# A change to a kernel

A Trainium2 kernel in raw Bass for eight cores. Each change is traced through the code before it is run; then its result is given, and at the end why.

## The inputs

From the reference program:

~~~python
kernel_name = 'mk_sandwich_d2_jaxref_1024_3e81e3'
~~~

The reference program's inputs, by name, type and shape, before any split over the cores:

~~~text
L0_attn_x: float32 [8, 4096, 1024]
L0_attn_gamma: float32 [1024]
L0_attn_w_qkv: float32 [3072, 1024]
L0_attn_w_out: float32 [1024, 1024]
L0_ffn_rhs: float32 [1024, 1024]
L1_attn_gamma: float32 [1024]
L1_attn_w_qkv: float32 [3072, 1024]
L1_attn_w_out: float32 [1024, 1024]
L1_ffn_qweights: int32 [6, 1024, 1024]
L1_ffn_scales: float32 [6, 1024, 64]
L1_ffn_biases: float32 [6, 1024]
L1_ffn_lora_a: float32 [6, 32, 1024]
L1_ffn_lora_b: float32 [6, 1024, 32]
L1_ffn_ln_gamma: float32 [3, 1024]
L1_ffn_ln_beta: float32 [3, 1024]
~~~

## The kernel

This version passes the check below. Parts that the changes do not touch are left out, as marked.

~~~python
import numpy as np
import ml_dtypes
import concourse.bass as bass
import concourse.mybir as mybir
from concourse.bass_utils import run_bass_kernel_spmd
F32 = mybir.dt.float32
BF16 = mybir.dt.bfloat16
I32 = mybir.dt.int32
AF = mybir.ActivationFunctionType
ALU = mybir.AluOpType
AX = mybir.AxisListType
BF = ml_dtypes.bfloat16
SEQ = 4096
D = 1024
NT = SEQ // 128
NQ = SEQ // 512
H = 8
DH = 128
NF = D // 128
SCALE_ATTN = float(DH) ** -0.5
C1 = float(np.sqrt(128.0))
MAGIC = 12582912.0
EPI_PART = 4
def _nop(e):
    return e.engine_nop() if hasattr(e, "engine_nop") else e.nop()
class Prog:
    ENGINES = ("sync", "vector", "scalar", "tensor", "gpsimd")
# ... lines 28 to 57 left out
    def sem(self, name):
        if name not in self.sems:
            self.sems[name] = self.nc.alloc_semaphore(name)
            self.counts[name] = 0
        return name
    def c(self, name):
        return self.counts.get(name, 0)
    def add(self, eng, fn, waits=(), inc=None, dma=False, chain=True):
        amt = 16 if dma else 1
        incs = inc if isinstance(inc, (list, tuple)) else ([inc] if inc else [])
        out = []
        for s in incs:
            self.sem(s)
            self.counts[s] += amt
            out.append((s, amt))
        ws = [(s, v) for (s, v) in waits if s is not None and v > 0]
        for s, _ in ws:
            self.sem(s)
        self.steps.append((eng, fn, ws, out[:1], dma, chain))
        for extra in out[1:]:
            self.steps.append((eng, _nop, [], [extra], False, True))
        return self.counts[incs[0]] if incs else 0
    def barrier(self):
        ws = [(s, self.c(s)) for s in self.counts if self.c(s) > 0]
        for eng in self.ENGINES:
            self.add(eng, _nop, waits=ws)
    def emit(self):
        steps = self.steps
        with self.nc.Block() as block:
            for eng_name in self.ENGINES:
                def mk(name):
                    def f(eng):
                        hw = {}
                        own = {}
                        for (e, fn, waits, incs, dma, chain) in steps:
                            if e != name:
                                continue
                            pend = []
                            if name != "tensor" and chain:
                                for (s, v) in own.items():
                                    if v > hw.get(s, 0):
                                        pend.append((s, v))
                                        hw[s] = v
                            for (s, v) in waits:
                                if v > hw.get(s, 0):
                                    pend.append((s, v))
                                    hw[s] = v
                            for (s, v) in pend[:-1]:
                                eng.wait_ge(self.sems[s], v)
                            inst = fn(eng)
                            if pend:
                                s, v = pend[-1]
                                inst._wait_ge(self.sems[s], v)
                            for (s, a) in incs:
                                inst.then_inc(self.sems[s], a)
                                if not dma:
                                    own[s] = own.get(s, 0) + a
                    return f
                getattr(block, eng_name)(mk(eng_name))
class Mem:
    def __init__(self, nc):
# ... lines 119 to 121 left out
        A = self._at
# ... lines 123 to 189 left out
        self.ps2 = [nc.alloc_psum_tensor(f"pp{i}", [128, 1024], F32) for i in range(4)]
# ... lines 191 to 193 left out
    def _at(self, name, shape, dtype, alias=None, sub=0):
        esize = {F32: 4, BF16: 2, I32: 4}[dtype]
        nbytes = int(np.prod(shape[1:])) * esize
        if alias is not None:
            off = self._offsets[alias] + sub
        else:
            off = self.off
            self.off += (nbytes + 31) & ~31
        t = self.nc.alloc_sbuf_tensor_at(name, shape, dtype, offset=off)
        self._offsets[name] = off
        return t
def col(M, i):
    return M.cols[:, i:i + 1]
def col2(M, i):
    return M.cols2[:, i:i + 1]
def emit_consts(p, M, io):
    nc = p.nc
    idb = nc.inline_tensor(np.eye(128, dtype=BF), "identb_c")
    p.add("sync", lambda e: e.dma_start(out=M.ident_bf[:], in_=idb.ap()),
          inc="dc", dma=True)
    p.add("vector", lambda e: e.memset(M.ones_col[:], 1.0), inc="vc")
    p.add("vector", lambda e: e.memset(M.onesK1[:], 1.0), inc="vc")
    p.add("vector", lambda e: e.memset(M.ones128[:], 1.0), inc="vc")
    p.add("vector", lambda e: e.memset(M.epscol[:], 1e-5), inc="vc")
    p.add("vector", lambda e: e.memset(M.eps11[:], 1e-5), inc="vc")
    for key, dst in (("gcols", M.gcol), ("lgcols", M.lgcol), ("lbcols", M.lbcol),
                     ("bcols", M.bcol)):
        if key in io:
            p.add("sync", lambda e, ap=io[key], dst=dst: e.dma_start(out=dst[:], in_=ap),
                  inc="dc", dma=True)
    p.dc = p.c("dc")
    p.vc = p.c("vc")
def engine_queues(p):
    def PE(fn, *waits, inc=False):
        p.add("tensor", fn, waits=[w for w in waits if w], inc="mm" if inc else None)
        return ("mm", p.c("mm"))
    def DV(fn, *waits):
        return ("ve", p.add("vector", fn, waits=[w for w in waits if w], inc="ve"))
    def AC(fn, *waits):
        return ("ae", p.add("scalar", fn, waits=[w for w in waits if w], inc="ae", chain=False))
    def GP(fn, *waits):
        return ("ge", p.add("gpsimd", fn, waits=[w for w in waits if w], inc="ge"))
    def DMA(out, in_, sem, *waits):
        v = p.add("sync", lambda e: e.dma_start(out=out, in_=in_),
                  waits=[w for w in waits if w], inc=sem, dma=True, chain=False)
        return (sem, v)
    return PE, DV, AC, GP, DMA
def rsqrt_eps(DV, var, y, vh, t, *waits):
    DV(lambda e: e.tensor_scalar(vh, var, 1e-5, -0.5, ALU.add, ALU.mult), *waits)
    DV(lambda e: e.tensor_scalar(y.bitcast(I32), vh.bitcast(I32), -0.5, 519526879.0,
                                 ALU.mult, ALU.add))
    for _ in range(3):
        DV(lambda e: e.scalar_tensor_tensor(t, y, y, vh, ALU.mult, ALU.mult))
        tok = DV(lambda e: e.tensor_scalar(y, t, 1.5, y, ALU.add, ALU.mult))
    return tok
def quantise_rhs(p, M, S, io, free):
    rhsT, rhs, rrow, rq = io["rhsT"], io["rhs"], io["rrow"], io["rq"]
    PE, DV, AC, GP, DMA = engine_queues(p)
    rb_free = None
    for o in range(NF):
        d = DMA(S.rb[:], rhsT[o * 128:(o + 1) * 128, :], "rb", rb_free, *free)
        yield
        rb_free = DV(lambda e, o=o: e.tensor_reduce(S.rmx[:, o:o + 1], S.rb[:], AX.X, ALU.max,
                                                    apply_absolute_value=True), d)
    DV(lambda e: e.tensor_scalar(S.rsc[:], S.rmx[:], 1e-12, 1.0 / 127.0, ALU.max, ALU.mult))
    d = DV(lambda e: e.reciprocal(S.rin[:], S.rsc[:]))
    for k, c in ((0, S.rsc), (1, S.rin)):
        st = ("rr", p.add("sync", lambda e, k=k, c=c: e.dma_start(
            out=rrow[k].rearrange("(o p) -> p o", p=128), in_=c[:], allow_slow_non_contiguous=True),
            waits=[d], inc="rr", dma=True, chain=False))
    yield
    ri_in = DMA(S.ri[:], rrow[1:2, :].broadcast_to([128, D]), "ri", st, *free)
    q_free = rb_free
    for j in range(NF):
# ... lines 268 to 276 left out
def fold_weights(p, M, S, io):
    qwT, scT, laN, lbT, wfold = (io[k] for k in ("qwT", "scT", "laN", "lbT", "wfold"))
    PE, DV, AC, GP, DMA = engine_queues(p)
    LORA = M.ps2[3]
# ... lines 281 to 283 left out
    def load_lora(i):
        lora_in[i] = [DMA(stg[k], src[i].rearrange("r (a b) -> r a b", b=256), f"fl{k}", stg_free)
                      for k, src in ((0, laN), (1, lbT))]
# ... lines 287 to 291 left out
    def load_q(n):
        i, j, s = n // NF, n % NF, n % 2
        q_in[n] = (DMA(S.fqi[:, s, :], qwT[i, j * 128:(j + 1) * 128, :], f"fq{s}", q_free[s]),
                   DMA(S.fsc[:, s, :], scT[i, 8 * j:8 * j + 8, :].unsqueeze(1).broadcast_to([8, 16, D]),
                       f"fs{s}", s_free[s]))
    def dequant(n):
        s = n % 2
        d1, d2 = q_in[n]
        qf = S.fqf[:, s, :]
        a = AC(lambda e: e.activation(qf, S.fqi[:, s, :], AF.Identity, bias=S.neg1[:],
                                      scale=1.0 / 7.5), d1, neg1_ok)
        s_free[s] = mul[n] = GP(lambda e: e.tensor_mul(qf, qf, S.fsc[:, s, :]), a, d2)
    def fold(n):
# ... lines 305 to 314 left out
        for hf in (0, 1):
            t = l_used = PE(lambda e, hf=hf: e.matmul(
                LORA[:, hf * 512:(hf + 1) * 512], S.fla[:, j * 128:(j + 1) * 128],
                S.flb[:, hf * 512:(hf + 1) * 512], start=True, stop=True, skip_group_check=True),
                *((lora_ok, lora_free) if hf == 0 else ()), inc=(hf == 1))
        if i % 2 == 0:
# ... lines 321 to 340 left out
def centre_biases(p, M, S, io, free):
    PE, DV, AC, GP, DMA = engine_queues(p)
    rb_free = None
    for i in range(3):
        d = DMA(S.rb[:], io["brow"][2 * i:2 * i + 1, :].broadcast_to([128, D]), "rb", rb_free, *free)
        yield
        rb_free = DV(lambda e: e.reduce_sum(S.fws[:, 0:1], S.rb[:], axis=AX.X), d)
        DV(lambda e: e.tensor_scalar(S.fws[:, 1:2], S.fws[:, 0:1], 1.0 / D, None, ALU.mult))
        DV(lambda e, i=i: e.tensor_scalar(M.bc[:, i, :], M.bcol[:, 2 * i, :], S.fws[:, 1:2], None,
                                          ALU.subtract), ("dc", p.dc))
class AttnMem:
    def __init__(self, nc, base):
# ... lines 353 to 355 left out
        def put(name, shape, dt, at=None):
            nonlocal off
            size = int(np.prod(shape[1:])) * {F32: 4, BF16: 2, I32: 4}[dt]
            o = off if at is None else at
            t = nc.alloc_sbuf_tensor_at("s_" + name, shape, dt, offset=o)
            if at is None:
                off += (size + 31) & ~31
            assert o + size <= self.end, (name, o + size, self.end)
            self.at[name] = o
            return t, o
# ... lines 366 to 403 left out
        self.q, _ = put("q", [128, 2, 8, 512], BF16, at=oxn)
        self.feat, _ = put("feat", [128, 2, 8, 512], BF16, at=owk)
        self.probs, _ = put("probs", [128, 4, 1024], BF16, at=oq)
        self.rb, _ = put("rb", [128, 1024], F32, at=owv + 8192)
        self.ri, _ = put("ri", [128, 1024], F32, at=owv + 12288)
        self.rq, _ = put("rq", [128, 512], BF16, at=owv + 10240)
        self.y, _ = put("y", [128, 2, 1024], F32, at=opr)
        self.rcp, _ = put("rcp", [128, 2, 512], F32, at=owv)
        self.hi, _ = put("hi", [128, 2, 512], BF16, at=owv + 4096)
        self.lo, _ = put("lo", [128, 2, 512], BF16, at=owv + 6144)
def emit_attn(p, M, S, io, layer, made=None, side=None, side_A=None):
    x_src, x_dst = io["x_src"], io["x_dst"]
    wqkvT, woutT, qspill = io["wqkvT"], io["woutT"], io["qspill"]
    gc = M.gcol[:, layer, :]
    PE, DV, AC, GP, DMA = engine_queues(p)
# ... lines 419 to 424 left out
    def load_x(t):
        b = t % 3
        x_in[t] = DMA(S.x[:, b, :], x_src[t * 128:(t + 1) * 128, :], f"sx{b}", x_free[b])
# ... lines 428 to 431 left out
    def prep_stats(t0):
# ... lines 433 to 440 left out
        a = AC(lambda e: e.activation(r8[:, 2:4], S.mv[:, :, 1], AF.Sqrt, bias=M.epscol[:]), d,
               ("vc", p.vc))
        DV(lambda e: e.reciprocal(y8[:, 0:2], r8[:, 2:4]), a)
        DV(lambda e: e.tensor_mul(r8[:, 0:2], r8[:, 0:2], y8[:, 0:2]))
        DV(lambda e: e.tensor_scalar(r8[:, 0:2], r8[:, 0:2], 32.0, 1e-12, ALU.mult, ALU.max))
        DV(lambda e: e.reciprocal(r8[:, 0:2], r8[:, 0:2]))
        DV(lambda e: e.scalar_tensor_tensor(cf[:, :, 1], r8[:, 0:2], 32.0, y8[:, 0:2], ALU.mult,
                                            ALU.mult))
# ... lines 449 to 458 left out
    def transposes(t):
        C, i, s = t // 4, t % 2, (t // 4) % 2
        for j in range(NF):
            tok = PE(lambda e, j=j, i=i: e.transpose(
                M.pb[i][:, j, :], S.prep[:, i, j * 128:(j + 1) * 128], M.ident_bf[:]),
                *((applied[t], pb_free[i], ("dc", p.dc)) if j == 0 else ()), inc=(j == NF - 1))
        prep_free[i] = tok
        ev = DV(lambda e, t=t, i=i, s=s: e.tensor_copy(
            S.xnT[:, s, :, (t % 4) * 128:(t % 4 + 1) * 128], M.pb[i][:]), tok, xnT_free[s])
        pb_free[i] = ev
        xn_ready[C] = ev
    w_in = {}
    def stage(m, fi):
        return S.wst[m * 8 + fi if m * 8 + fi < 20 else m * 8 + fi - 20]
    def load_w(m, off, tiles, *waits):
        for fi in tiles:
            w_in[m, fi] = DMA(stage(m, fi)[:], wqkvT[fi * 128:(fi + 1) * 128, off:off + D],
                              f"sw{m}{fi}", *waits)
    def cast_w(m, fi, eng):
# ... lines 478 to 482 left out
        elif eng == "a":
            tok = AC(lambda e: e.activation(wb[:, fi, :], src[:], AF.Copy, scale=g[:, fi:fi + 1]),
                     w_in[m, fi], gq_ok)
        else:
# ... lines 487 to 514 left out
    kv_last = None
    for C in range(NQ):
        s = C % 2
        xr = xn_ready.get(C)
# ... lines 519 to 521 left out
        def norm(i):
            nonlocal nn
            b = nn % 2
            mv = PE(lambda e, i=i, b=b: e.matmul(pf[4 + b], M.ones128[:], S.sq[:, i % 4, :],
                                                 start=True, stop=True, skip_group_check=True),
                    sq_tok[i], nrm_free[b], ("vc", p.vc), inc=True)
            sq_free[i % 4] = mv
            dst = S.kmax if i < 8 else S.qmax
            nrm_free[b] = DV(lambda e, i=i, b=b, C=C: e.reduce_max(
                dst[:, i % 8, C:C + 1], pf[4 + b], axis=AX.X), mv)
            nn += 1
        for g in range(24):
            b = ng % 4
            ng += 1
            wb, wt = ((S.wk, S.wq, S.wv)[g // 8], w_ok[g // 8].items())
            o = g % 8
            for fi in range(NF):
                if g < 16:
                    fn = lambda e, b=b, fi=fi, o=o, wb=wb, xn=xn: e.matmul(
                        pf[b], wb[:, fi, o * 128:(o + 1) * 128], xn[:, fi, :],
                        start=(fi == 0), stop=(fi == NF - 1))
                else:
                    tt, hf = o // 2, o % 2
                    fn = lambda e, b=b, fi=fi, tt=tt, hf=hf, xn=xn: e.matmul(
                        pf[b], xn[:, fi, tt * 128:(tt + 1) * 128],
                        S.wv[:, fi, hf * 512:(hf + 1) * 512],
                        start=(fi == 0), stop=(fi == NF - 1))
                tok = PE(fn, *((xr, grp_free[b], *wt) if fi == 0 else ()), inc=(fi == NF - 1))
            if g < 8:
                ev = AC(lambda e, o=o, b=b, C=C: e.activation(
                    S.kT[:, o, C * 512:(C + 1) * 512], pf[b], AF.Copy), tok, kt_free if C == NQ - 1 else None,
                    *(cast_all if C else ()))
                sq_tok[g] = GP(lambda e, o=o, C=C: e.tensor_mul(
                    S.sq[:, o % 4, :], S.kT[:, o, C * 512:(C + 1) * 512],
                    S.kT[:, o, C * 512:(C + 1) * 512]), ev, sq_free[g % 4])
                k_last = ev
            elif g < 16:
                ev = AC(lambda e, o=o, b=b: e.activation(S.qst[:, o, :], pf[b], AF.Copy),
                        tok, q_stored)
                sq_tok[g] = GP(lambda e, o=o: e.tensor_mul(
                    S.sq[:, o % 4, :], S.qst[:, o, :], S.qst[:, o, :]), ev, sq_free[g % 4])
                qe = ev
            else:
                ev = DV(lambda e, o=o, b=b, C=C: e.tensor_copy(
                    S.v[:, C * 4 + o // 2, (o % 2) * 512:(o % 2 + 1) * 512], pf[b]),
                    tok, *(cast_all if C else ()))
                v_last = ev
            grp_free[b] = ev
            if made is None and C == 0 and g < 16:
                cast_w(1 + g // 8, g % 8, "ag"[g % 2] if g < 8 else "vg"[g % 2])
                cast_all = [x for w in w_ok for x in w.items()]
            if g % 2 == 0 or g == 23:
                kt_free = next(extra, kt_free)
            if 3 <= g < 19:
                norm(g - 3)
            if g == 17:
                q_stored = DMA(qspill[C], S.qst[:], "sqs", qe, sq_tok[15])
                q_store[C] = q_stored
            if made is None and C + 1 < NQ:
                t = 4 * C + 4
                if g == 2:
                    prep_stats(t)
                elif g == 8:
                    transposes(t)
                elif g == 9:
                    transposes(t + 1)
                elif g == 10:
                    prep_stats(t + 2)
                elif g == 19:
                    transposes(t + 2)
                elif g == 20:
                    transposes(t + 3)
        xnT_free[s] = tok
    for _ in extra:
        pass
    if side_A:
        done = [(s, p.c(s)) for s in ("ve", "fo0", "fo1")]
        for eng in ("sync", "vector", "gpsimd"):
            p.add(eng, _nop, waits=done)
    A_mm = ("mm", p.c("mm"))
    sq_done = sq_tok[15]
    for C in range(1, NQ):
        DV(lambda e, C=C: e.tensor_max(S.kmax[:, :, C], S.kmax[:, :, C], S.kmax[:, :, C - 1]))
    DV(lambda e: e.tensor_scalar(S.negM[:], S.qmax[:], -0.5 * C1, None, ALU.mult))
    negM_ok = DV(lambda e: e.scalar_tensor_tensor(S.negM[:], S.kmax[:], -0.5 / C1, S.negM[:],
                                                  ALU.mult, ALU.add))
    q_in = {}
    q_free = [A_mm, A_mm]
    def load_q(qt):
        q_in[qt] = DMA(S.q[:, qt % 2, :, :], qspill[qt], f"sq{qt % 2}", q_free[qt % 2], q_store[qt])
    load_q(0)
    load_q(1)
    wo_in = [DMA(S.wost[fi][:], woutT[fi * 128:(fi + 1) * 128, :], f"sw0{fi}", A_mm)
             for fi in range(NF)]
    for fi in range(NF):
        for hf in (0, 1):
            DV(lambda e, fi=fi, hf=hf: e.bn_stats(
                S.bst[:, 0, hf, :], S.wost[fi][:, hf * 512:(hf + 1) * 512]), wo_in[fi])
        DV(lambda e: e.bn_aggr(S.mv[:, 0, :], S.bst[:, 0, :, :]))
        wo_ok = DV(lambda e, fi=fi: e.tensor_scalar(
            S.wo[:, fi, :], S.wost[fi][:], S.mv[:, 0, 0:1], None, ALU.subtract), A_mm)
    steps = [(qt, h, pr) for qt in range(NQ) for h in range(H) for pr in range(2 * qt + 2)]
    RS, MISC = pf[4], pf[5]
    PS = [M.ps2[0], M.ps2[1]]
    PO = [M.pb32[0][:], M.pb32[1][:]]
    st = {"rs": nrm_free[0], "misc": nrm_free[1]}
    s_free = [(grp_free[0], grp_free[1]), (grp_free[2], grp_free[3])]
    po_free = [pb_free[0], pb_free[1]]
    rcp_free = [None, None]
    hl_free = [None, None]
    probs_free = [q_stored, q_stored, q_stored, q_stored]
    feat_free = [wo_ok, wo_ok]
    y_free = [sq_done, sq_done]
    s_tok, last_S = {}, {}
    def pieces(qt, pr):
        if pr < 2 * qt:
            return [(2 * pr, 0, 0), (2 * pr + 1, 0, 512)]
        j = 2 * (pr - 2 * qt)
        return [(4 * qt + j, j * 128, 0), (4 * qt + j + 1, (j + 1) * 128, 512 - j * 128)]
    def width(qt, pr):
        return 1024 if pr < 2 * qt else (896 if pr == 2 * qt else 384)
    def emit_S(i):
        qt, h, pr = steps[i]
        b = i % 2
        for n, (kc, q0, c0) in enumerate(pieces(qt, pr)):
            s_tok[i] = PE(lambda e, kc=kc, q0=q0, c0=c0, b=b, h=h, qt=qt: e.matmul(
                PS[b][:, c0:c0 + 512 - q0], S.kT[:, h, kc * 128:(kc + 1) * 128],
                S.q[:, qt % 2, h, q0:512], start=True, stop=True, skip_group_check=True),
                *((q_in[qt], k_last, *s_free[b]) if n == 0 else ()), inc=(n == 1))
        last_S[qt] = s_tok[i]
    def emit_exp(i):
        qt, h, pr = steps[i]
        b, w, sl = i % 2, width(qt, pr), i % 4
        tok = AC(lambda e, b=b, w=w, sl=sl, h=h, qt=qt: e.activation(
            S.probs[:, sl, 0:w], PS[b][:, 0:w], AF.Exp, bias=S.negM[:, h, qt:qt + 1], scale=1.0),
            s_tok[i], negM_ok, probs_free[sl])
        s_free[b] = (tok,)
        if pr >= 2 * qt:
            step = 512 if pr == 2 * qt else 256
            view = S.probs[:, sl, 0:2 * step].rearrange("p (a b) -> p a b", b=step)[:, :, 0:128]
            tok = GP(lambda e, view=view: e.affine_select(
                view, view, [[0, 2], [1, 128]], ALU.is_ge, 0.0, base=0, channel_multiplier=-1), tok)
        return tok
    def emit_AV(i, ready):
        qt, h, pr = steps[i]
        po, sl = PO[h % 2], i % 4
        n = 2 * qt + 2
        for k, (kc, q0, c0) in enumerate(pieces(qt, pr)):
            first, last = (pr == 0 and k == 0), (pr == n - 1 and k == 1)
            tok = PE(lambda e, kc=kc, q0=q0, c0=c0, sl=sl, h=h, po=po, first=first, last=last: e.matmul(
                po[:, q0:512], S.v[:, kc, h * 128:(h + 1) * 128], S.probs[:, sl, c0:c0 + 512 - q0],
                start=first, stop=last, skip_group_check=True),
                *((ready, v_last, po_free[h % 2]) if k == 0 else ()), inc=last)
        return tok
    def emit_RS(i, toks):
        qt, h, pr = steps[i]
        for k, (kc, q0, c0) in enumerate(pieces(qt, pr - 1) + pieces(qt, pr)):
            sl = (i - 1 + k // 2) % 4
            if qt == 0:
                out, ones = RS[:, q0:512], M.ones128[:]
                first = k == 0
            else:
                out, ones = RS[32 * k:32 * k + 32, q0:512], M.ones128[:, 0:32]
                first = pr == 1
            tok = PE(lambda e, out=out, ones=ones, sl=sl, c0=c0, q0=q0, first=first, pr=pr, qt=qt: e.matmul(
                out, ones, S.probs[:, sl, c0:c0 + 512 - q0], start=first,
                stop=(pr == 2 * qt + 1), skip_group_check=True),
                *((st["rs"], *toks) if k == 0 else ()), inc=(k == 3))
        probs_free[(i - 1) % 4] = probs_free[i % 4] = tok
        return tok
    def head_end(qt, h, av, rs):
        k = h % 2
        hi, lo = S.hi[:, k, :], S.lo[:, k, :]
        DV(lambda e: e.tensor_copy(hi, RS), rs, hl_free[k], wo_ok)
        d = DV(lambda e: e.tensor_sub(lo, RS, hi))
        st["rs"] = d
        def later():
            w = S.sel[:, 1 if qt == 0 else 0, :]
            PE(lambda e: e.matmul(MISC, w, hi, start=True, stop=False, skip_group_check=True),
               d, st["misc"], sel_ok)
            t = PE(lambda e: e.matmul(MISC, w, lo, start=False, stop=True, skip_group_check=True),
                   inc=True)
            hl_free[k] = t
            r = DV(lambda e: e.reciprocal(S.rcp[:, k, :], MISC), t)
            st["misc"] = r
            f = DV(lambda e: e.tensor_mul(S.feat[:, qt % 2, h, :], PO[k], S.rcp[:, k, :]),
                   av, feat_free[qt % 2])
            po_free[k] = f
            st["feat", qt] = f
        return later
    xb_in, xb_free = {}, [A_mm, A_mm, A_mm]
    x_free_A = list(x_free)
    def load_xb(t):
        b = t % 3
        xb_in[t] = DMA(S.x[:, b, :], x_src[t * 128:(t + 1) * 128, :], f"sx{b}", xb_free[b], x_free_A[b])
    for t in range(3):
        load_xb(t)
    def out_group(qt, n):
        tt, hf = n // 2, n % 2
        t, ys = qt * 4 + tt, tt % 2
        for fi in range(NF):
            tok = PE(lambda e, fi=fi, tt=tt, hf=hf: e.matmul(
                MISC, S.feat[:, qt % 2, fi, tt * 128:(tt + 1) * 128],
                S.wo[:, fi, hf * 512:(hf + 1) * 512], start=(fi == 0), stop=(fi == NF - 1),
                skip_group_check=True),
                *((st["feat", qt], st["misc"], wo_ok) if fi == 0 else ()), inc=(fi == NF - 1))
        feat_free[qt % 2] = tok
        DV(lambda e: e.bn_stats(S.bst[:, 0, hf, :], MISC), tok)
        st["misc"] = DV(lambda e: e.tensor_copy(S.y[:, ys, hf * 512:(hf + 1) * 512], MISC), y_free[ys])
        if hf == 1:
            DV(lambda e: e.bn_aggr(S.mv[:, 0, :], S.bst[:, 0, :, :]))
            rsqrt_eps(DV, S.mv[:, 0, 1:2], S.y8[:, 0:1], S.t8[:, 0:1], S.t8[:, 1:2])
            b = t % 3
            r = DV(lambda e: e.scalar_tensor_tensor(
                S.x[:, b, :], S.y[:, ys, :], S.y8[:, 0:1], S.x[:, b, :], ALU.mult, ALU.add), xb_in[t])
            y_free[ys] = r
            xb_free[b] = DMA(x_dst[t * 128:(t + 1) * 128, :], S.x[:, b, :], f"so{b}", r)
            if t + 3 < NT:
                load_xb(t + 3)
    N = len(steps)
    more = side(p, M, S, io, (A_mm, wo_ok)) if side else iter(())
    emit_S(0)
    emit_S(1)
    ready = {}
    todo = []
    out_q = []
    for i in range(N):
        qt, h, pr = steps[i]
        ready[i] = emit_exp(i)
        if i + 2 < N:
            emit_S(i + 2)
        if pr == 0 and h == 0:
            if qt > 0 and qt + 1 < NQ:
                q_free[(qt + 1) % 2] = last_S[qt - 1]
                load_q(qt + 1)
        av = emit_AV(i, ready[i])
        if pr % 2 == 1:
            rs = emit_RS(i, [ready[i - 1], ready[i]])
        if pr == 2 * qt + 1:
            todo.append((i + 2, head_end(qt, h, av, rs)))
        while todo and todo[0][0] <= i:
            todo.pop(0)[1]()
            if h == 0 and qt > 0 and ("feat", qt - 1) in st and not out_q and pr <= 2:
                out_q = [(qt - 1, n) for n in range(8)]
        if i > 150 and i % 8 == 4:
            next(more, None)
        per = max(1, (2 * qt + 2) * H // 10)
        if out_q and (i % per == 0):
            out_group(*out_q.pop(0))
    for _, f in todo:
        f()
    for n in range(8):
        out_group(NQ - 1, n)
class MidMem:
    def __init__(self, nc, S):
        def put(name, shape, dt, at):
            return nc.alloc_sbuf_tensor_at("m_" + name, shape, dt, offset=at)
        k = S.at["kT"]
        self.x = put("x", [128, 10, 1024], F32, k)
        self.d = put("d", [128, 2, 1024], F32, k + 40960)
        self.y = put("y", [128, 2, 1024], F32, k + 49152)
        self.rs = put("rs", [128, 1024], F32, k + 57344)
        self.junk = put("junk", [128, 1024], BF16, k + 61440)
        small = k + 63488
        def col(name, shape, dt=F32):
            nonlocal small
            t = put(name, shape, dt, small)
            small += (int(np.prod(shape[1:])) * 4 + 31) & ~31
            assert small <= k + 65536
            return t
        self.bst, self.bs2 = col("bst", [128, 2, 6]), col("bs2", [128, 2, 6])
        self.mv, self.mv2 = col("mv", [128, 2, 2]), col("mv2", [128, 2, 2])
        self.amax, self.sd, self.rstd = [col(n, [128, 2]) for n in ("amax", "sd", "rstd")]
        self.ls, self.inv, self.eps = col("ls", [128, 2]), col("inv", [128, 2]), col("eps", [128, 3, 2])
        self.sum, self.ssq = col("sum", [128, 2, 2]), col("ssq", [128, 2])
        self.m1, self.v1, self.s1 = [col(n, [128, 2]) for n in ("m1", "v1", "s1")]
        self.r1, self.nb1 = col("r1", [128, 2]), col("nb1", [128, 2])
        self.sv, self.sve, self.l2 = [col(n, [128, 2]) for n in ("sv", "sve", "l2")]
        self.cf, self.nb = col("cf", [128, 2]), col("nb", [128, 2])
        self.q = put("q", [128, 4, 1024], BF16, S.at["v"])
        self.xn = [put(f"xn{C}", [128, 8, 512], BF16,
                       S.at["v"] + (C + 1) * 8192 if C < 7 else S.at["xnT"]) for C in range(NQ)]
        self.w = put("w", [128, 8, 1024], BF16, S.at["xnT"] + 8192)
        self.qT = put("qT", [128, 2, 8, 128], BF16, S.at["sq"])
def emit_mid(p, M, S, Z, io):
    x_src, x_dst, wqkvT = io["x_src"], io["x_dst"], io["wqkvT"]
    PE, DV, AC, GP, DMA = engine_queues(p)
    ident = M.ident_bf[:]
    TRQ = M.pb
    TRX = [b.bitcast(BF16).rearrange("p (a b) -> p a b", b=128) for b in M.pf[4:6]]
    NB = NT // 2
    F = {"x": [None] * 10, "xs": [None] * 10, "d": [None] * 2, "q": [None] * 4, "y": [None] * 2,
         "qT": [None] * 2, "trq": [None] * 2, "trx": [None] * 2, "ps": [None] * 2,
         "prep": [None] * 2, "st": [None] * 3}
    x_in, d_tok, q_tok, qT_tok, y_tok, x2_tok, xn_tok, rdy = {}, {}, {}, {}, {}, {}, {}, {}
    def X(t):
        return Z.x[:, t % 10, :]
    def load_x(t):
        x_in[t] = DMA(X(t), x_src[t * 128:(t + 1) * 128, :], f"mx{t % 10}", F["x"][t % 10],
                      F["xs"][t % 10])
    gc = M.gcol[:, 1, :]
    gq_ok = DV(lambda e: e.tensor_scalar(S.gq[:], gc, SCALE_ATTN, None, ALU.mult), ("dc", p.dc))
    wlist = [(m, fi) for m in range(3) for fi in range(NF)]
    w_in = {}
    def load_w(n):
        m, fi = wlist[n]
        off = (D, 0, 2 * D)[m]
        w_in[n] = DMA(S.x[:, n % 3, :], wqkvT[fi * 128:(fi + 1) * 128, off:off + D], f"sx{n % 3}",
                      F["st"][n % 3])
    def cast_w(n):
        m, fi = wlist[n]
        wb, g = ((S.wk, gc), (S.wq, S.gq[:]), (S.wv, gc))[m]
        F["st"][n % 3] = GP(lambda e: e.tensor_scalar(
            wb[:, fi, :], S.x[:, n % 3, :], g[:, fi:fi + 1], 0.0, ALU.mult, ALU.add),
            w_in[n], gq_ok)
        if n + 3 < 24:
            load_w(n + 3)
    def P1(n):
        for i in (0, 1):
            t = 2 * n + i
            for hf in (0, 1):
                DV(lambda e, t=t, hf=hf: e.bn_stats(Z.bst[:, hf, :], X(t)[:, hf * 512:hf * 512 + 512]),
                   x_in[t])
            a = DV(lambda e, i=i: e.bn_aggr(Z.mv[:, i, :], Z.bst[:]), rdy.get("d1"))
            d_tok[t] = AC(lambda e, t=t, i=i: e.activation(
                Z.d[:, t % 2, :], X(t), AF.Identity, bias=Z.mv[:, i, 0:1], scale=-1.0),
                a, F["d"][t % 2])
        rdy["sd"] = AC(lambda e: e.activation(Z.sd[:], Z.mv[:, :, 1], AF.Sqrt, bias=M.epscol[:]),
                       a, rdy.get("p2"), ("vc", p.vc))
        rdy["d1"] = rdy["sd"]
    def P2(n):
        for i in (0, 1):
            t = 2 * n + i
            DV(lambda e, t=t, i=i: e.tensor_reduce(Z.amax[:, i:i + 1], Z.d[:, t % 2, :], AX.X, ALU.max,
                                                   apply_absolute_value=True), d_tok[t])
    def P3(n):
        DV(lambda e: e.reciprocal(Z.rstd[:], Z.sd[:]), rdy["sd"])
        DV(lambda e: e.tensor_mul(Z.ls[:], Z.amax[:], Z.rstd[:]))
        DV(lambda e: e.tensor_scalar(Z.ls[:], Z.ls[:], 1e-12, 1.0 / 127.0, ALU.max, ALU.mult))
        DV(lambda e: e.reciprocal(Z.ls[:], Z.ls[:]))
        DV(lambda e: e.scalar_tensor_tensor(Z.inv[:], Z.ls[:], -1.0, Z.rstd[:], ALU.mult, ALU.mult))
        rdy["p2"] = DV(lambda e: e.scalar_tensor_tensor(Z.eps[:, n % 3, :], Z.ls[:], 1e-5, Z.ls[:],
                                                        ALU.mult, ALU.mult))
        for i in (0, 1):
            t = 2 * n + i
            r = DV(lambda e, t=t, i=i: e.tensor_scalar(
                Z.d[:, t % 2, :], Z.d[:, t % 2, :], Z.inv[:, i:i + 1], MAGIC, ALU.mult, ALU.add))
            q_tok[t] = F["d"][t % 2] = AC(lambda e, t=t: e.activation(
                Z.q[:, t % 4, :], Z.d[:, t % 2, :], AF.Copy, bias=-MAGIC), r, F["q"][t % 4])
    def Q(t):
        i = t % 2
        for j in range(NF):
            tok = PE(lambda e, j=j: e.transpose(TRQ[i][:, j, :], Z.q[:, t % 4, j * 128:(j + 1) * 128],
                                                ident),
                     *((q_tok[t], F["trq"][i], ("dc", p.dc)) if j == 0 else ()), inc=(j == NF - 1))
        F["q"][t % 4] = tok
        qT_tok[t] = F["trq"][i] = AC(lambda e: e.activation(Z.qT[:, i, :, :], TRQ[i], AF.Copy), tok,
                                     F["qT"][i])
    g_tok = {}
    def G(t):
        i = t % 2
        for hf in (0, 1):
            for j in range(NF):
                tok = PE(lambda e, j=j, hf=hf: e.matmul(
                    M.ps2[i][:, hf * 512:(hf + 1) * 512], Z.qT[:, i, j, :],
                    Z.w[:, j, hf * 512:(hf + 1) * 512], start=(j == 0), stop=(j == NF - 1)),
                    *((qT_tok[t], w_ok, F["ps"][i]) if j == 0 else ()), inc=(j == NF - 1))
        F["qT"][i] = g_tok[t] = tok
    def Y(t):
        i = t % 2
        y = F["ps"][i] = DV(lambda e: e.scalar_tensor_tensor(
            Z.y[:, i, :], M.ps2[i][:], 1.0, Z.rs[:], ALU.mult, ALU.mult,
            accum_out=Z.sum[:, 0, i:i + 1]), g_tok[t], rs_ok, F["y"][i])
        y_tok[t] = rdy["jk"] = AC(lambda e: e.activation(
            Z.junk[:], Z.y[:, i, :], AF.Square, accum_out=Z.ssq[:, i:i + 1]), y, rdy.get("e1"),
            rdy.get("jk"))
    def E1(n):
        DV(lambda e: e.tensor_scalar(Z.m1[:], Z.sum[:, 0, :], 1.0 / D, None, ALU.mult))
        DV(lambda e: e.tensor_mul(Z.v1[:], Z.m1[:], Z.m1[:]))
        DV(lambda e: e.scalar_tensor_tensor(Z.v1[:], Z.ssq[:], 1.0 / D, Z.v1[:], ALU.mult,
                                            ALU.subtract), y_tok[2 * n + 1])
        d = rdy["e1"] = DV(lambda e: e.tensor_add(Z.v1[:], Z.v1[:], Z.eps[:, n % 3, :]))
        rdy["s1"] = AC(lambda e: e.activation(Z.s1[:], Z.v1[:], AF.Sqrt), d)
    def E2(n):
        DV(lambda e: e.reciprocal(Z.r1[:], Z.s1[:]), rdy["s1"], rdy.get("z"))
        d = DV(lambda e: e.scalar_tensor_tensor(Z.nb1[:], Z.m1[:], -1.0, Z.r1[:], ALU.mult, ALU.mult))
        for i in (0, 1):
            t = 2 * n + i
            a = rdy["z"] = AC(lambda e, i=i: e.activation(
                Z.y[:, i, :], Z.y[:, i, :], AF.Identity, bias=Z.nb1[:, i:i + 1],
                scale=Z.r1[:, i:i + 1]), d)
            x2_tok[t] = F["y"][i] = GP(lambda e, t=t, i=i: e.tensor_add(X(t), X(t), Z.y[:, i, :]),
                                       a, d_tok[t])
            F["xs"][t % 10] = DMA(x_dst[t * 128:(t + 1) * 128, :], X(t), f"mo{t % 10}", x2_tok[t])
    def L1(n):
        for i in (0, 1):
            t = 2 * n + i
            for hf in (0, 1):
                DV(lambda e, t=t, hf=hf: e.bn_stats(Z.bs2[:, hf, :], X(t)[:, hf * 512:hf * 512 + 512]),
                   x2_tok[t])
            d = DV(lambda e, i=i: e.bn_aggr(Z.mv2[:, i, :], Z.bs2[:]), rdy.get("sv"))
        AC(lambda e: e.activation(Z.sv[:], Z.mv2[:, :, 1], AF.Sqrt), d, rdy.get("l1"))
        rdy["sv"] = AC(lambda e: e.activation(Z.sve[:], Z.mv2[:, :, 1], AF.Sqrt, bias=M.epscol[:]))
    def L2(n):
        DV(lambda e: e.reciprocal(Z.sve[:], Z.sve[:]), rdy["sv"])
        DV(lambda e: e.tensor_mul(Z.l2[:], Z.sv[:], Z.sve[:]))
        rdy["l1"] = DV(lambda e: e.tensor_scalar(Z.l2[:], Z.l2[:], 32.0, 1e-12, ALU.mult, ALU.max))
        DV(lambda e: e.reciprocal(Z.l2[:], Z.l2[:]))
        DV(lambda e: e.scalar_tensor_tensor(Z.cf[:], Z.l2[:], 32.0, Z.sve[:], ALU.mult, ALU.mult),
           rdy.get("xn"))
        d = rdy["l1"] = DV(lambda e: e.scalar_tensor_tensor(Z.nb[:], Z.mv2[:, :, 0], -1.0, Z.cf[:],
                                                            ALU.mult, ALU.mult))
        for i in (0, 1):
            t = 2 * n + i
            xn_tok[t] = F["x"][t % 10] = rdy["xn"] = AC(lambda e, t=t, i=i: e.activation(
                S.prep[:, i, :], X(t), AF.Identity, bias=Z.nb[:, i:i + 1], scale=Z.cf[:, i:i + 1]),
                d, F["prep"][i])
            if t + 10 < NT:
                load_x(t + 10)
    def T(t):
        i = t % 2
        for j in range(NF):
            tok = PE(lambda e, j=j: e.transpose(TRX[i][:, j, :], S.prep[:, i, j * 128:(j + 1) * 128],
                                                ident),
                     *((xn_tok[t], F["trx"][i], ("dc", p.dc)) if j == 0 else ()), inc=(j == NF - 1))
        F["prep"][i] = tok
        F["trx"][i] = AC(lambda e: e.activation(
            Z.xn[t // 4][:, :, t % 4 * 128:(t % 4 + 1) * 128], TRX[i], AF.Copy), tok)
    for t in range(4):
        load_x(t)
    w_ok = DMA(Z.w[:], io["rq"].rearrange("j p o -> p j o"), "mw")
    rs_ok = DMA(Z.rs[:], io["rrow"][0:1, :].broadcast_to([128, D]), "mr")
    for t in range(4, 10):
        load_x(t)
# ... lines 956 to 994 left out
        def put(name, shape, dt, at=None):
            nonlocal off
            size = int(np.prod(shape[1:])) * {F32: 4, BF16: 2, I32: 4}[dt]
            o = off if at is None else at
            t = nc.alloc_sbuf_tensor_at("f_" + name, shape, dt, offset=o)
            if at is None:
                off += (size + 31) & ~31
            assert o + size <= end, (name, o + size, end)
            return t, o
# ... lines 1004 to 1022 left out
def emit_f1(p, M, F, io):
    wfold, brow, x_src, x_dst = io["wfold"], io["brow"], io["x_src"], io["x_dst"]
    PE, DV, AC, GP, DMA = engine_queues(p)
    pf = M.pf
    ident = M.ident_bf[:]
    ST, TR = M.pb32[1], M.pb[0]
    S = {"h_free": [None] * 6, "prep_free": [None] * 4, "xp_free": [None] * 2, "tr_free": None,
# ... lines 1030 to 1036 left out
    def load_xp(t):
        b = t % 2
        xp_in[t] = DMA(F.xp[:, b, :], x_src[t * 128:(t + 1) * 128, :], f"fx{b}", S["xp_free"][b])
    def pro_stats(t):
# ... lines 1041 to 1049 left out
        prepped[t] = S["xp_free"][b] = AC(lambda e: e.activation(
            F.prep[:, k, :], xs, AF.Identity, bias=cf[:, 1:2], scale=cf[:, 0:1]), d,
            S["prep_free"][k])
        if t + 2 < NT:
            load_xp(t + 2)
    def pro_transpose(t):
        g, k = t // 4, t % 4
        for j in range(NF):
            tok = PE(lambda e, j=j: e.transpose(TR[:, j, :], F.prep[:, k, j * 128:(j + 1) * 128],
                                                ident),
                     *((prepped[t], S["tr_free"], ("dc", p.dc)) if j == 0 else ()),
                     inc=(j == NF - 1))
        S["prep_free"][k] = tok
        hb = h_buf[g]
        h_ready[g] = S["tr_free"] = AC(lambda e: e.activation(
            F.h[hb][:, :, t % 4 * 128:(t % 4 + 1) * 128], TR, AF.Copy), tok,
            S["h_free"][hb] if g > 5 else None)
    def bank():
        b = S["nm"] % 6
        S["nm"] += 1
        return b
    def stat(oc, sq):
        k, s = sq
        t = PE(lambda e: e.matmul(ST, M.ones128[:], F.sq[:, k, :], start=(oc == 0),
                                  stop=(oc == NF - 1), skip_group_check=True),
               s, *((S["st_free"], ("vc", p.vc)) if oc == 0 else ()), inc=True)
        S["sq_free"][k] = t
        return t
    def Y1(g, blk, hook):
        i, hb, yb = 2 * blk, h_buf[g], g % 4
        sqt = []
        for oc in range(NF):
            b = bank()
            for j in range(NF):
                tok = PE(lambda e, j=j, oc=oc, b=b: e.matmul(
                    pf[b], F.w[i][:, j, oc * 128:(oc + 1) * 128], F.h[hb][:, j, :],
                    start=(j == 0), stop=(j == NF - 1)),
# ... lines 1087 to 1092 left out
            S["nsq"] += 1
            sqt.append((k, GP(lambda e, oc=oc, k=k: e.tensor_mul(
                F.sq[:, k, :], F.yg[yb][:, oc, :], F.yg[yb][:, oc, :]), ev, S["sq_free"][k])))
            if oc >= 3:
# ... lines 1097 to 1099 left out
        k = g % 2
        rs = F.r[:, k, :]
        def norm():
            for o in range(NF - 3, NF):
                t = stat(o, sqt[o])
            S["st_free"] = a = AC(lambda e: e.activation(
                rs, ST, AF.Sqrt, bias=M.epscol[:], scale=1.0 / D), t, S["r_free"][k], ("vc", p.vc))
            DV(lambda e: e.reciprocal(rs, rs), a)
        def act(ocs):
            for oc in ocs:
                n = S["nu"] % 2
                S["nu"] += 1
                d = DV(lambda e, oc=oc, n=n: e.tensor_mul(F.u[:, n, :], F.yg[yb][:, oc, :], rs),
                       S["u_free"][n])
                g_ready[g] = S["u_free"][n] = AC(lambda e, oc=oc, n=n: e.activation(
                    F.yg[yb][:, oc, :], F.u[:, n, :], AF.Gelu, bias=M.lbcol[:, blk, oc:oc + 1],
                    scale=M.lgcol[:, blk, oc:oc + 1]), d, ("dc", p.dc))
            S["r_free"][k] = d
        return {1: [norm], 3: [lambda: act((0, 1))], 4: [lambda: act((2, 3))],
                5: [lambda: act((4, 5))], 6: [lambda: act((6, 7))]}
    def Y2(g, blk, hook):
        i, hb, yb = 2 * blk + 1, h_buf[g], g % 4
        for oc in range(NF):
            b = bank()
            for j in range(NF):
                tok = PE(lambda e, j=j, oc=oc, b=b: e.matmul(
                    pf[b], F.w[i][:, j, oc * 128:(oc + 1) * 128], F.yg[yb][:, j, :],
                    start=(j == 0), stop=(j == NF - 1)),
# ... lines 1128 to 1135 left out
    def load_xf(t):
        b = t % 2
        xf_in[t] = DMA(F.xf[:, b, :], x_src[t * 128:(t + 1) * 128, :], f"fr{b}", S["xf_free"][b])
    def Y2_last(g, hook):
        hb, yb = h_buf[g], g % 4
        def tile(tt):
# ... lines 1142 to 1144 left out
            for hf in (0, 1):
                b = bank()
                bs.append(b)
                for j in range(NF):
                    PE(lambda e, j=j, b=b, hf=hf: e.matmul(
                        pf[b], F.yg[yb][:, j, cols], F.w[5][:, j, hf * 512:(hf + 1) * 512],
                        start=(j == 0), stop=False, skip_group_check=True),
                        *((g_ready[g], w_ready[5], S["m_free"][b], h_ready[g]) if j == 0 else ()))
                PE(lambda e, b=b, hf=hf: e.matmul(
                    pf[b], F.s32[:], F.b5[:, hf * 512:(hf + 1) * 512], start=False, stop=False,
                    skip_group_check=True), b5_ok)
                for c in range(4):
                    tok = PE(lambda e, c=c, b=b, hf=hf: e.matmul(
                        pf[b][:, c * 128:(c + 1) * 128], F.h[hb][:, hf * 4 + c, cols], ident,
                        start=False, stop=(c == 3), skip_group_check=True), inc=(c == 3))
                DV(lambda e, b=b, hf=hf: e.bn_stats(F.bst[:, hf, :], pf[b]), tok)
                if hf == 0:
# ... lines 1162 to 1167 left out
            for hf, b in enumerate(bs):
                a = S["m_free"][b] = AC(lambda e, b=b, hf=hf: e.activation(
                    F.yf[:, k, hf * 512:(hf + 1) * 512], pf[b], AF.Identity, bias=rr[:, 1:2],
                    scale=rr[:, 0:1]), d, S["yf_free"][k], b5_ok)
            xb = t % 2
            o = S["yf_free"][k] = GP(lambda e: e.tensor_add(
# ... lines 1174 to 1185 left out
    def load_w(i):
        w_ready[i] = DMA(F.w[i][:], wfold[i], f"fw{i}")
# ... lines 1188 to 1190 left out
    def at(slot, fn):
        if slot < 0:
            fn()
        else:
            plan[slot // 8][slot % 8].append(fn)
    for t in range(4):
        pro_stats(t)
# ... lines 1198 to 1221 left out
        def hook(oc, u=u):
            for fn in plan[u][oc]:
                fn()
# ... lines 1225 to 1231 left out
def _new_prog():
    nc = bass.Bass("TRN2", target_bir_lowering=False, dynamic_dma_scratch_size=512)
    p = Prog(nc)
    p.probs_gate_g = [None, None]
    M = Mem(nc)
    return nc, p, M
def _finish(p):
    p.add("sync", _nop, waits=[(s, p.c(s)) for s in ("do0", "do1")])
    p.emit()
def build_fused_program():
    nc, p, M = _new_prog()
    S = AttnMem(nc, M._offsets["sqjunk"])
    x = nc.dram_tensor("x", [SEQ, D], F32, kind="ExternalInput").ap()
    out = nc.dram_tensor("out", [SEQ, D], F32, kind="ExternalOutput").ap()
    xbuf = nc.dram_tensor("xbuf", [SEQ, D], F32, kind="Internal").ap()
    wqkvT0 = nc.dram_tensor("wqkvT0", [D, 3 * D], F32, kind="ExternalInput").ap()
    woutT0 = nc.dram_tensor("woutT0", [D, D], F32, kind="ExternalInput").ap()
    wqkvT1 = nc.dram_tensor("wqkvT1", [D, 3 * D], F32, kind="ExternalInput").ap()
    woutT1 = nc.dram_tensor("woutT1", [D, D], F32, kind="ExternalInput").ap()
    gcols = nc.dram_tensor("gcols", [128, 2, 8], F32, kind="ExternalInput").ap()
    rhsT = nc.dram_tensor("rhsT", [D, D], F32, kind="ExternalInput").ap()
    qwT = nc.dram_tensor("qwT", [6, D, D], I32, kind="ExternalInput").ap()
    scT = nc.dram_tensor("scT", [6, 64, D], F32, kind="ExternalInput").ap()
    laN = nc.dram_tensor("laN", [6, 32, D], F32, kind="ExternalInput").ap()
    brow = nc.dram_tensor("brow", [6, D], F32, kind="ExternalInput").ap()
    lbT = nc.dram_tensor("lbT", [6, 32, D], F32, kind="ExternalInput").ap()
    lgcols = nc.dram_tensor("lgcols", [128, 3, 8], F32, kind="ExternalInput").ap()
    lbcols = nc.dram_tensor("lbcols", [128, 3, 8], F32, kind="ExternalInput").ap()
    bcols = nc.dram_tensor("bcols", [128, 6, 8], F32, kind="ExternalInput").ap()
    wfold = nc.dram_tensor("wfold", [6, 128, 8, D], BF16, kind="Internal").ap()
    rrow = nc.dram_tensor("rrow", [2, D], F32, kind="Internal").ap()
    rq = nc.dram_tensor("rq", [8, 128, D], BF16, kind="Internal").ap()
    rhs = nc.dram_tensor("rhs", [D, D], F32, kind="ExternalInput").ap()
    qspill = nc.dram_tensor("qspill", [NQ, 128, H, 512], BF16, kind="Internal").ap()
# ... lines 1266 to 1269 left out
    emit_attn(p, M, S, io, 0, side=quantise_rhs)
# ... lines 1271 to 1276 left out
    emit_attn(p, M, S, io, 1, made, side_A=fold_weights, side=centre_biases)
# ... lines 1278 to 1303 left out
def kernel(**inputs):
    ins = {k: np.asarray(v) for k, v in inputs.items()}
    w = _layout_weights(ins)
    xs = [np.ascontiguousarray(ins["L0_attn_x"][b]) for b in range(8)]
    cores = list(range(8))
    nc = build_fused_program()
    in_maps = [dict(w, x=xs[b]) for b in range(8)]
    res = run_bass_kernel_spmd(nc, in_maps, core_ids=cores)
    return np.stack([res.results[b]["out"] for b in range(8)], axis=0)
~~~

## The check

Each version is built for the chip and then run in the instruction-level simulator with its race detector on. The run must end, and the outputs must be finite and agree with the reference within bounds. A version can fail by a data race, a semaphore race, a deadlock, NaN or inf, wrong values, a read of memory that it has not written, or a refusal by the build. The simulator fills memory that was never written with NaN and refuses most reads of bytes that still belong to an earlier tile.

## Change 1, to the kernel above

~~~diff
--- before.py
+++ after.py
@@ -695,20 +695,24 @@
         DV(lambda e: e.tensor_copy(hi, RS), rs, hl_free[k], wo_ok)
         d = DV(lambda e: e.tensor_sub(lo, RS, hi))
         st["rs"] = d
-        def later():
+        def totals():
             w = S.sel[:, 1 if qt == 0 else 0, :]
             PE(lambda e: e.matmul(MISC, w, hi, start=True, stop=False, skip_group_check=True),
                d, st["misc"], sel_ok)
-            t = PE(lambda e: e.matmul(MISC, w, lo, start=False, stop=True, skip_group_check=True),
-                   inc=True)
-            hl_free[k] = t
-            r = DV(lambda e: e.reciprocal(S.rcp[:, k, :], MISC), t)
-            st["misc"] = r
+            st["tot", k] = hl_free[k] = PE(lambda e: e.matmul(
+                MISC, w, lo, start=False, stop=True, skip_group_check=True), inc=True)
+            st["misc"] = None
+        def divide():
+            l = st["misc"] = AC(lambda e: e.activation(S.rcp[:, k, :], MISC, AF.Ln), st["tot", k],
+                                po_free[k], A_mm)
+            r = AC(lambda e: e.activation(S.rcp[:, k, :], S.rcp[:, k, :], AF.Exp, scale=-1.0), l)
             f = DV(lambda e: e.tensor_mul(S.feat[:, qt % 2, h, :], PO[k], S.rcp[:, k, :]),
-                   av, feat_free[qt % 2])
+                   av, feat_free[qt % 2], r)
             po_free[k] = f
             st["feat", qt] = f
-        return later
+            if h == H - 1 and qt + 1 < NQ:
+                out_q.extend((qt, n) for n in range(8))
+        return totals, divide
     xb_in, xb_free = {}, [A_mm, A_mm, A_mm]
     x_free_A = list(x_free)
     def load_xb(t):
@@ -757,16 +761,16 @@
         av = emit_AV(i, ready[i])
         if pr % 2 == 1:
             rs = emit_RS(i, [ready[i - 1], ready[i]])
-        if pr == 2 * qt + 1:
-            todo.append((i + 2, head_end(qt, h, av, rs)))
         while todo and todo[0][0] <= i:
             todo.pop(0)[1]()
-            if h == 0 and qt > 0 and ("feat", qt - 1) in st and not out_q and pr <= 2:
-                out_q = [(qt - 1, n) for n in range(8)]
+        if pr == 2 * qt + 1:
+            totals, divide = head_end(qt, h, av, rs)
+            todo += [(i + 2, totals), (i + (2 if qt == 0 else 4), divide)]
+            todo.sort(key=lambda x: x[0])
         if i > 150 and i % 8 == 4:
             next(more, None)
         per = max(1, (2 * qt + 2) * H // 10)
-        if out_q and (i % per == 0):
+        if out_q and i % per == 0 and st["misc"]:
             out_group(*out_q.pop(0))
     for _, f in todo:
         f()
~~~

### Trace

1. The hunks in order.
   - `head_end`: `later` splits into `totals` (two PE matmuls into MISC = `pf[5]`, `st["tot", k]`, `st["misc"] = None`) and `divide`. In `divide`, ScalarE Ln reads MISC and writes `S.rcp[:, k]`, ScalarE Exp runs in place, and the DV multiply writes `S.feat[:, qt % 2, h]`. The DV reciprocal goes.
   - `divide` for h = 7 extends `out_q` with eight groups. The old refill at h == 0, pr <= 2 goes.
   - Main loop: the `todo` drain moves before the new `head_end`. `totals` is due at i+2, and `divide` at i+2 (qt = 0) or i+4, with a stable sort.
   - `out_group` is now issued only when `i % per == 0 and st["misc"]`.

2. Arithmetic: exp(-ln(s)) = 1/s for a positive softmax sum. ScalarE may read PSUM and write fp32 SBUF, so the operands are legal. The Trainium skill (ScalarE: Activation LUTs) allows exp an error of up to 400 ULP, which is small in fp32. The result itself is not in danger here.

3. Is `S.rcp` ordered? AC is built with `chain=False`, but Exp waits on `l`, so its read of the Ln output is ordered. Ln waits on `po_free[k]`, the multiply of head h-2 that last read this half. `A_mm` covers the wv bytes under it. The multiply waits on `r`. Closed.

4. Is MISC ordered? Ln waits `st["tot", k]`, the token of the lo matmul. The next MISC writer waits on `st["misc"] = l`. While it is None, could another `totals` or `out_group` be emitted without a wait? For qt = 1 a head is 4 steps: end e, totals e+2, divide e+4, next totals e+6. For qt = 0 totals and divide share step e+2. `out_group` is barred by the new test. Closed by `st["misc"]` in that test.

5. Is PO[k] protected? For qt = 1, a head ending at e has its divide at e+4, and the head with the same k starts at e+5. Within a step the AV comes before the drain, but e+4 < e+5. For qt = 0, the divide is at e+2 and the reuse at e+3. `po_free` is current in both cases.

6. Does feat stay intact until its eight groups are emitted? `feat[qt % 2]` is rewritten from the first divide of qt+2, with a wait on `feat_free[qt % 2]`, which holds only the latest group emitted so far. So all eight groups must be emitted before that divide. The blocked steps now matter, since each head blocks e+2 and e+3.

7. Step numbers: qt 0 is 0..15, qt 1 is 16..47, qt 2 is 48..95, qt 3 starts at 96. The divide of qt 0, h 7 comes at 17 and queues (0, 0..7). In qt 1, per = 32 // 10 = 3. Heads end at 19, 23, ..., 47, so the blocked steps are 21, 22, 25, 26, 29, 30, 33, 34, 37, 38, 41, 42, 45, 46, then 49, 50. Multiples of 3 from 18: 18 passes, 21 is blocked, 24 and 27 pass, 30 and 33 are blocked, 36 and 39 pass, 42 and 45 are blocked. Five groups go out, n = 0..4.

8. In qt 2, per = 48 // 10 = 4. Step 48 emits n = 5 and step 52 emits n = 6. Head 0 of qt 2 ends at 53, so `totals` is at 55 and 55, 56 are blocked. Step 56 is therefore lost. At 57 `divide` writes `S.feat[:, 0, 0]` for qt 2, waiting only for group n = 6. Group (0, 7) is emitted at 60 and reads `S.feat[:, 0, fi, 384:512]` for fi = 0..7, of which fi = 0 now holds qt 2's head.

9. Is that read a race or an ordered wrong read? At 60, `emit_AV` starts head 2 and puts `po_free[0]`, which is the multiply of step 57, on the PE queue before `out_group`. PE therefore reads after the write. This case is ordered, and it puts qt 2's head 0 into columns 512..1023 of rows 384..511: finite wrong values.

10. Does the backlog later meet a step without such a wait? The eight groups of qt 1 were queued at 51, behind (0, 7). In qt 2 the heads end at 53, 59, ..., 95. The blocked steps are 55, 56, 61, 62, 67, 68, 73, 74, 79, 80, 85, 86, 91, 92, 97, 98. Multiples of 4 after 60: 64, 72, 76, 84, 88 pass and 68, 80, 92 are blocked, so (1, 0..4) go out. In qt 3, per = 64 // 10 = 6: step 96 emits (1, 5) and 102 emits (1, 6). Step 108 is the next multiple.

11. Head 0 of qt 3 covers 96..103, so its `divide` is at 107. Its DV multiply `f` writes `S.feat[:, 1, 0, :]`, with waits on `av` of head 0, on `feat_free[1]` = the token of (1, 6), and on `r`. The group (1, 7) is emitted at 108 and its PE matmul fi = 0 reads `S.feat[:, 1, 0, 384:512]`. Its waits are `st["feat", 1]` (the old multiply of qt 1, h 7), `st["misc"]` (the Ln of step 107) and `wo_ok`.

12. Could anything else order this pair? At 108 the current head is h = 1 (104..111), so `emit_AV` waits `po_free[1]`, not `po_free[0]`. pr is 4, so no `emit_RS` comes. `emit_S(110)` waits for an exp token on ScalarE, which precedes nothing of `f`. The `st["rs"]` subtraction was queued at 103, before `f`. Head 2 waits `po_free[0]` only at 112, behind the read. In the other direction, `f` waits for no PE token later than (1, 6). The Ln token frees MISC but comes before both Exp and `f`. So a VectorE write and a TensorE read share bytes with no order. The Trainium skill's architecture page says engines run in parallel and synchronise only through semaphores, so queue position does not help across the two.

13. Remaining places: the last qt does not extend `out_q` and the tail loop emits its groups itself; `hl_free[k]` is set in `totals` before its next use. The left-out lines (`cast_w`, `quantise_rhs` and others) do not touch the feat order traced here.

14. Weighing: the lag of `out_group` behind feat reuse gives an ordered wrong read at 60 and an unordered write/read pair at 108. Wrong values show only in the comparison at the end, while the race detector stops at the unordered pair during the run. The emission order is fixed by Python, so the missing wait is there on every run. The forecast is a data race on `S.feat`, with wrong values as the second fault.

Verdict before the run: it fails with a data race (chance of passing: 3 in 100).

### Result

The version failed with a data race.

~~~text
RaceCondition: Single-core race (core 0)
READ(s_feat_170) without proper synchronization with prior op WRITE(s_feat_170) which is DVE instruction #664, but this READ is only synchronized with DVE instructions through #663.
Prior Instruction I-2065 : DVE TensorTensor wait:S[ae]>=326 out=[dt.bfloat16@s_feat_170_set+4096:[[8192, 128], [1, 512]]] in=[dt.float32@pp3_set:[[1024, 128], [1, 512]], dt.float32@s_rcp_176_set:[[1024, 128], [1, 512]]] op=AluOpType.mult  update:S[ve]++1
Current Instruction I-12447 :  PE Matmult out=[dt.float32@pp2_set+512:[[1024, 128], [1, 512]]] in=[dt.bfloat16@s_wq_128_set+512:[[8192, 128], [1, 512]], dt.bfloat16@s_feat_170_set+4480:[[8192, 128], [1, 128]]] start_tensor_calc=True stop_tensor_calc=False tile_size=(128, 128) tile_position=(0, 0) 
~~~

## Trying a fix

Step 11 found it: DVE #664 (I-2065) writes `S.feat[:, 1, 0, :]` at +4096, and I-12447 reads +4480, column 384, in group (1, 7). The cure belongs in `i % per == 0 and st["misc"]`: blocked turns must be postponed, not lost.

~~~diff
--- before.py
+++ after.py
@@ -750,4 +750,5 @@
     todo = []
     out_q = []
+    out_at = 0
     for i in range(N):
         qt, h, pr = steps[i]
@@ -771,5 +772,6 @@
             next(more, None)
         per = max(1, (2 * qt + 2) * H // 10)
-        if out_q and i % per == 0 and st["misc"]:
+        if out_q and i >= out_at and st["misc"]:
+            out_at = i + per
             out_group(*out_q.pop(0))
     for _, f in todo:
~~~

In qt 1 the groups go out at steps 17, 20, 23, 27, 31, 35, 39 and 43; in qt 2 at 51, 57, up to 93. Counted likewise, qt 3 to 7 each emit all eight before they end, so `feat_free` holds group 7's token before `feat` is rewritten. `st["misc"]` still keeps groups out of the interval between `totals` and `divide`. The main risk is a later fault in the Ln and Exp path, hidden until now. Chance of passing: 88 in 100.

The patched version passed the check.

The pass confirms the postponed turns: the race is gone, the outputs agree, and the Ln and Exp path named as the main risk held. It does not test the two hunks apart, and the patched version was not run on a chip. The patch cures the fault by emission order, adding no wait. Only the pacing on multiples of `per` is given up; `totals`, `divide` and the `st["misc"]` test stay.

## Why change 1 failed

The deciding rule is in the code: `feat_free` holds only the latest group emitted, so all eight groups must be emitted before the slot's first multiply of qt + 2.

Before the change `st["misc"]` was never None and no multiple of `per` was skipped. A block holds about ten, enough for its eight groups.

A chip would be harmed too: engines synchronise only through semaphores, and group (0, 7) already reads overwritten data in order.

The trace in hindsight. The forecast of a data race was right. Steps 10 and 11 decided it and hold, naming the very pair in the message. Step 12 reaches the right conclusion, but its sentence that `f` waits for no PE token later than (1, 6) is false: `f` waits for `av`, emitted at 103 after (1, 6) at 102, and through `r` for the `totals` token of step 105. Both come before (1, 7) at 108, so the pair stays unordered. The second fault, the ordered wrong read of (0, 7) at 60, is not shown by the failing run, since the detector stopped it with the race. By count the patched version lacks it: (0, 7) is emitted at 43, before the multiply at 57. The failing run does not settle the accuracy of Ln followed by Exp; the patched version passed with it.

To carry over. When an emission loop gains a guard that can skip its slots, count the emissions by hand over several blocks. Each consumer must be emitted before the producer that reuses its buffer, because the free token covers only the consumers emitted so far.
